# A change to a kernel

A Trainium2 kernel in Tile for eight cores. Each change is traced through the code before it is run; then its result is given, and at the end why.

## The inputs

From the reference program:

~~~python
kernel_name = 'mk_seq_preln_d1_jaxref_r4_4bebd8'
~~~

The reference program's inputs, by name, type and shape, before any split over the cores:

~~~text
L0_attn_x: bfloat16 [4, 2048, 256]
L0_attn_Wq: bfloat16 [256, 128]
L0_attn_bq: bfloat16 [128]
L0_attn_Wk: bfloat16 [256, 128]
L0_attn_bk: bfloat16 [128]
L0_attn_Wv: bfloat16 [256, 128]
L0_attn_bv: bfloat16 [128]
L0_attn_Wa: bfloat16 [256, 1]
L0_attn_ba: bfloat16 [1]
L0_attn_Wb: bfloat16 [256, 1]
L0_attn_bb: bfloat16 [1]
L0_attn_Wg: bfloat16 [256, 128]
L0_attn_bg: bfloat16 [128]
L0_attn_Wo: bfloat16 [128, 256]
L0_attn_bo: bfloat16 [256]
L0_ffn_gamma_x: bfloat16 [256]
L0_ffn_gamma_slot: bfloat16 [256]
L0_ffn_slot_embeds: bfloat16 [8, 128, 256]
L0_ffn_w1: bfloat16 [256, 1024]
L0_ffn_w2: bfloat16 [1024, 256]
~~~

## The kernel

This version passes the check below. Parts that the changes do not touch are left out, as marked.

~~~python
import numpy as np
import ml_dtypes
import concourse.bass as bass
import concourse.tile as tile
from concourse import mybir
from concourse.libnrt import PhysicalAddress, get_dma_mask_from_physical, logical_to_physical_core_id
F32 = mybir.dt.float32
BF = mybir.dt.bfloat16
ACT = mybir.ActivationFunctionType
ALU = mybir.AluOpType
AX = mybir.AxisListType
PIECES = [[0], [1], [2], [3], [4], [5], [6], [7]]
RG = [list(range(8))]
HEAD = 78.0
ZMIN = 1e-33
CORES = ("core_a", "core_b", "hbm")
def input_shard_spec():
    return {
        "L0_attn_x": (("core_a", "core_b"), "hbm", None),
        "L0_ffn_slot_embeds": (CORES, None, None),
    }
def _constants():
    i = np.arange(128)
    ident = (i[:, None] == i[None, :]).astype(np.float32)
    ms = []
    for l in range(6):
        m = 1 << l
        bs, bt = i[:, None] // m, i[None, :] // m
        ms.append(-((bs % 2 == 0) & (bt == bs + 1)).astype(np.float32))
    return np.concatenate([ident] + ms, axis=1).astype(ml_dtypes.bfloat16)
def kernel(tc: tile.TileContext, ins: dict, outs: list) -> None:
    nc = tc.nc
    out = outs[0]
    P = 128
    NT = 8
    x = ins["L0_attn_x"]
    W = {k: ins["L0_attn_W" + k] for k in "qkvabgo"}
    b_ = {k: ins["L0_attn_b" + k] for k in "qkvabgo"}
    cst = nc.inline_tensor(_constants(), name="cst")
    odd = nc.inline_tensor(
        np.tile((np.arange(8) % 2).astype(np.float32)[:, None], (1, 128)), name="oddcore"
    )
    with tc.sbuf_pool(name="sb", bufs=1) as sb:
        ps_cm = tc.psum_pool(name="ps", bufs=1)
        ps, n1, n2 = ps_cm.__enter__(), 4, 2
        def one():
            return ps.tile([P, 512], F32, name="one", tag="one", bufs=n1)
        def oneb():
            return ps.tile([P, 1024], BF, name="oneb", tag="one", bufs=n1)
        def two():
            return ps.tile([P, 1024], F32, name="two", tag="two", bufs=n2)
        def twob():
            return ps.tile([P, 2048], BF, name="twob", tag="two", bufs=n2)
        v4 = lambda p_: p_[:, 0:512].rearrange("p (j t) -> p j t", t=P)
        G = [slice(0, 4), slice(4, 8)]
        xs = sb.tile([P, NT, 256], BF, name="xs")
        xr = x.rearrange("a (j p) d -> p (a j) d", p=P)
        for g in range(4):
            eng = nc.sync if g % 2 == 0 else nc.scalar
            eng.dma_start(out=xs[:, 2 * g:2 * g + 2, :], in_=xr[:, 2 * g:2 * g + 2, :])
        consts = sb.tile([P, 7, P], BF, name="consts")
        cr = cst[:, :].rearrange("p (l t) -> p l t", l=7)
        wq = sb.tile([P, 2, P], BF, name="wq")
        wg = sb.tile([P, 2, P], BF, name="wg")
        wkv = sb.tile([P, 2, 256], BF, name="wkv")
        wab = sb.tile([P, 2, 2], BF, name="wab")
        wo = sb.tile([P, 256], BF, name="wo")
        se = sb.tile([P, 256], BF, name="se")
        w1 = sb.tile([P, 2, 1024], BF, name="w1")
        w2 = sb.tile([P, 8, 256], BF, name="w2")
        bkv = sb.tile([1, 256], BF, name="bkv")
        bo = sb.tile([1, 256], BF, name="bo")
        bob = sb.tile([P, 256], BF, name="bob")
        bcb = sb.tile([P, 4], BF, name="bcb")
        gam = sb.tile([P, 2, 2], BF, name="gam")
        hodd = sb.tile([P, 1], F32, name="hodd")
        row = lambda h: h.rearrange("(a n) -> a n", a=1)
        wr = lambda k: W[k].rearrange("(k p) c -> p k c", p=P)
        nc.sync.dma_start(out=consts[:, 0, :], in_=cr[:, 0, :])
        nc.sync.dma_start(out=wab[:, :, 0:1], in_=wr("a"))
# ... lines 81 to 101 left out
        at_cm = tc.sbuf_pool(name="at", bufs=1)
        at = at_cm.__enter__()
        ones = sb.tile([1, P], BF, name="ones")
        nc.vector.memset(ones[:], 1.0)
        mhalf = sb.tile([P, NT], F32, name="mhalf")
        nc.vector.memset(mhalf[:], -0.5)
        warm = sb.tile([P, 512], BF, name="warm")
        nc.vector.memset(warm[:], 0.0)
        def heat(n):
            pw = one()
            for _ in range(n):
                nc.tensor.matmul(pw[:], warm[:, 0:P], warm[:], start=True, stop=True)
        Xs = [None] + [at.tile([P, NT, P], BF, name=f"X{l}") for l in range(1, 7)]
        for l in range(1, 6):
            nc.vector.memset(Xs[l][:].bitcast(F32), 0.0)
        pin = tc.keep_in_program_order
        order = tc.manual_schedule(
            engines={mybir.EngineType.PE, mybir.EngineType.DVE, mybir.EngineType.Activation, mybir.EngineType.Pool})
        order.__enter__()
        pid = nc.partition_id()
        heat(19)
        def rpow(o, i, c, op):
            nc.gpsimd.tensor_scalar(o, i, c, None, op)
            nc.gpsimd.tensor_tensor(o, o, mhalf[:, 0:o.shape[1]], ALU.pow)
        ia = at.tile([P, NT, P], BF, name="ia")
        nc.scalar.copy(out=ia[:], in_=ident.unsqueeze(1).to_broadcast([P, NT, P]))
        nc.scalar.preload_act_table_set("sigmoid_and_others")
        st = at.tile([P, NT, 6], F32, name="st1")
        mv = at.tile([P, NT, 2], F32, name="mv1")
        rstd = at.tile([P, NT], F32, name="rstd1")
        nmr = at.tile([P, NT], F32, name="nmr1")
        xn = at.tile([P, NT, 256], BF, name="xn")
        xnT = at.tile([P, 2, NT, P], BF, name="xnT")
        bc = sb.tile([P, 4], F32, name="bc")
# ... lines 136 to 144 left out
        def kv_bias():
            for g in range(2):
                pkv.append(two()[:].rearrange("p (c j t) -> p c j t", c=2, t=P))
                for c in range(2):
                    nc.tensor.matmul(pkv[g][:, c], ones[:], bkv[:, c * P:(c + 1) * P].unsqueeze(1).to_broadcast([1, 4, P]),
                                     start=True, stop=False)
        def xnt(g, k):
            e = nc.vector.tensor_copy if k == 0 else nc.scalar.copy
            e(out=xnT[:, k, G[g], :], in_=v4(ptx[g][k]))
        for g in range(2):
            sl = G[g]
            nc.vector.scalar_tensor_tensor(nmr[:, sl], mv[:, sl, 0], -1.0, rstd[:, sl], ALU.mult, ALU.mult)
            for j in range(4 * g, 4 * g + 4):
                if j % 4 != 1:
                    if j == 7:
                        xnt(0, 0)
                    nc.vector.tensor_scalar(xn[:, j, :], xs[:, j, :], mv[:, j, 0:1], rstd[:, j:j + 1],
                                            ALU.subtract, ALU.mult)
                else:
                    nc.scalar.activation(xn[:, j, :], xs[:, j, :], ACT.Identity, bias=nmr[:, j:j + 1], scale=rstd[:, j:j + 1])
            for k in range(2):
# ... lines 166 to 175 left out
        qT = at.tile([P, NT, P], BF, name="qT")
        gT = at.tile([P, NT, P], BF, name="gT")
        arow = at.tile([P, NT, P], F32, name="arow")
        brw = at.tile([P, NT, P], BF, name="brw")
        bcol = at.tile([P, NT], F32, name="bcol")
        a0b = at.tile([1, NT], BF, name="a0b")
        D = at.tile([P, NT, P], BF, name="D")
        Db = at.tile([P, NT, P], BF, name="Db")
        kn = at.tile([P, NT, P], BF, name="kn")
        bv_bk = at.tile([P, NT, 256], BF, name="bvbk")
        kss = at.tile([P, NT], F32, name="kss")
        kri = at.tile([P, NT], F32, name="kri")
        kjunk = at.tile([P, P], BF, name="kjunk")
        qg = at.tile([P, NT, P], BF, name="qg")
        nbg = at.tile([P, NT], F32, name="nbg")
        gC = at.tile([P, NT], F32, name="gC")
        dcol = at.tile([P, NT], F32, name="dcol")
        dk = at.tile([P, NT, P], BF, name="dk")
        gI = at.tile([P, NT, P], BF, name="gI")
        knT = at.tile([P, NT, P], BF, name="knT")
        B = at.tile([P, NT, P], BF, name="B")
        Bl = [at.tile([P, NT, P], BF, name=f"B{l}") for l in range(6)]
        T = at.tile([P, NT, P], BF, name="T")
        R = at.tile([P, NT, P], BF, name="R")
        wm = at.tile([P, 2], F32, name="wm")
        sej = at.tile([P, 256], F32, name="sej")
        xsc = at.tile([P, NT, 256], BF, name="xsc")
        woc = at.tile([P, 256], BF, name="woc")
        seT = sb.tile([P, 2, P], BF, name="seT")
        ssq = at.tile([P, 2], F32, name="ssq")
        sen = at.tile([P, 256], BF, name="sen")
        gcol = at.tile([P, 2], F32, name="gcol")
        gxc = sb.tile([P, 2], F32, name="gxc")
        SL = at.tile([P, 2, 5, P], BF, name="SL")
        MN = at.tile([P, 2, 5, 2, P], BF, name="MN")
        bc4 = lambda c, sl: c[:, sl].unsqueeze(2).to_broadcast([P, 4, P])
        fl = lambda t: t.rearrange("p j t -> p (j t)")
        mk = lambda l: consts[:, 1 + l, :].unsqueeze(1).to_broadcast([P, 4, P])
        def proj(g, kind):
            pp = one()
            for k in range(2):
                if kind in "ab":
                    lhs = wab[:, k, "ab".index(kind):"ab".index(kind) + 1].to_broadcast([P, P])
                else:
                    lhs = (wq if kind == "q" else wg)[:, k, :]
                nc.tensor.matmul(pp[:], lhs, xnT[:, k, G[g], :], start=(k == 0), stop=(k == 1))
            return pp
        def alpha(g):
            sl = G[g]
            pa = proj(g, "a")
            nc.scalar.activation(arow[:, sl, :], v4(pa), ACT.Sigmoid, bias=bc[:, 2:3])
            nc.vector.tensor_copy(out=a0b[0:1, sl], in_=arow[0:1, sl, 0])
            nc.vector.memset(arow[:, sl, 0:1], 0.0)
            nc.vector.tensor_tensor_scan(fl(D[:, sl, :]), fl(arow[:, sl, :]), fl(ia[:, sl, :]), 0.0, ALU.mult, ALU.add)
        def kv(g, c):
            cs = slice(c * P, (c + 1) * P)
            for j in range(4 * g, 4 * g + 4):
                for k in range(2):
                    nc.tensor.matmul(pkv[g][:, c, j % 4, :], xnT[:, k, j, :], wkv[:, k, cs], start=False, stop=(k == 1 and j % 4 == 3))
        def norms(g):
            for j in range(4 * g, 4 * g + 4):
                nc.scalar.activation(kjunk[:], pkv[g][:, 0, j % 4, :], ACT.Square, accum_out=kss[:, j:j + 1])
            rpow(kri[:, G[g]], kss[:, G[g]], 1e-24, ALU.max)
        def keys(g):
            nc.vector.tensor_mul(kn[:, G[g], :], pkv[g][:, 0], bc4(kri, G[g]))
            pt = oneb()
            for j in range(4 * g, 4 * g + 4):
                nc.tensor.transpose(pt[:, (j % 4) * P:(j % 4 + 1) * P], kn[:, j, :], ident)
            return pt
        def keys_t(g, pt):
            nc.vector.tensor_copy(out=knT[:, G[g], :], in_=v4(pt))
            pb2 = one()
            for j in range(4 * g, 4 * g + 4):
                nc.tensor.matmul(pb2[:, (j % 4) * P:(j % 4 + 1) * P], knT[:, j, :], knT[:, j, :], start=True, stop=True)
            return pb2
        def beta(g):
            pb = proj(g, "b")
            nc.scalar.activation(brw[:, G[g], :], v4(pb), ACT.Sigmoid, bias=bc[:, 3:4])
        def gram(g, pb2):
            nc.vector.tensor_mul(B[:, G[g], :], v4(pb2), Db[:, G[g], :])
            nc.vector.tensor_mul(Bl[0][:, G[g], :], B[:, G[g], :], mk(0))
        def level0(g):
            pt = one()
            nc.tensor.matmul(pt[:], ident, ia[:, G[g], :], start=True, stop=False)
            for j in range(4 * g, 4 * g + 4):
                nc.tensor.matmul(pt[:, (j % 4) * P:(j % 4 + 1) * P], Bl[0][:, j, :], ident, start=False, stop=(j % 4 == 3))
            nc.scalar.copy(out=T[:, G[g], :], in_=v4(pt))
        def level0_r(g):
            sl = G[g]
            nc.vector.tensor_mul(Bl[1][:, sl, :], B[:, sl, :], mk(1))
            nc.vector.tensor_add(R[:, sl, :], ia[:, sl, :], Bl[0][:, sl, :])
        def beta_v(js):
            for j in js:
                nc.scalar.activation(bv_bk[:, j, 0:P], pkv[j // 4][:, 1, j % 4, :], ACT.Copy, scale=bcol[:, j:j + 1])
        alpha(0)
        alpha(1)
# ... lines 272 to 311 left out
        def gamma_col():
            pc = one()
            for j in range(NT):
                nc.tensor.matmul(pc[:, j:j + 1], D[0:1, j, :], a0b[0:1, j:j + 1], start=True, stop=True)
            nc.vector.scalar_tensor_tensor(nbg[:], pc[:, 0:NT], -1.0, bcol[:], ALU.mult, ALU.mult)
        def gamma_row(g):
            if g == 0:
                pg.append(two())
                pgv.append(pg[0][:].rearrange("p (j t) -> p j t", t=P))
            for j in range(4 * g, 4 * g + 4):
                nc.tensor.matmul(pg[0][:, j * P:(j + 1) * P], a0b[0:1, j:j + 1].to_broadcast([1, P]), D[0:1, j, :], start=True, stop=True)
            if g == 1:
                nc.vector.tensor_copy(out=gC[:], in_=pgv[0][:, :, P - 1])
        def bk(js):
            for j in js:
                nc.vector.tensor_scalar(bv_bk[:, j, P:256], kn[:, j, :], nbg[:, j:j + 1], None, ALU.mult)
        pqg = {}
        def qg_mm(kind, g, ks=(0, 1)):
            if g == 0 and 0 in ks:
                pqg[kind] = two()
            for k in ks:
                nc.tensor.matmul(pqg[kind][:, 512 * g:512 * g + 512], (wq if kind == "q" else wg)[:, k, :], xnT[:, k, G[g], :],
                                 start=(k == 0), stop=(k == 1))
        def q_out(h):
            nc.scalar.activation(qT[:, 2 * h:2 * h + 2, :], pqg["q"][:, 256 * h:256 * h + 256].rearrange("p (j t) -> p j t", t=P),
                                 ACT.Identity, bias=bc[:, 0:1])
        def g_out(g):
            return nc.scalar.activation(gT[:, G[g], :], v4(pqg["g"][:, 512 * g:512 * g + 512]), ACT.Sigmoid, bias=bc[:, 1:2])
        def q_gamma(g):
            return nc.vector.tensor_mul(qg[:, G[g], :], qT[:, G[g], :], pgv[0][:, G[g], :])
        heat1 = lambda: heat(1)
        def embed_norm():
            nc.scalar.activation(sej[:], se[:], ACT.Square, accum_out=ssq[:, 0:1])
            rpow(ssq[:, 1:2], ssq[:, 0:1], 1e-24, ALU.max)
        def slot_embeds():
            nc.vector.tensor_scalar(sen[:], se[:], ssq[:, 1:2], None, ALU.mult)
            nc.vector.tensor_copy(out=gxc[:], in_=gam[:, 0, :])
            nc.vector.scalar_tensor_tensor(gcol[:], gam[:, 0, :], 16.0, gam[:, 1, :], ALU.mult, ALU.mult)
            pt = oneb()
            for k in range(2):
                nc.tensor.transpose(pt[:, k * P:(k + 1) * P], sen[:, k * P:(k + 1) * P], ident)
            for k in range(2):
                nc.vector.tensor_scalar(seT[:, k, :], pt[:, k * P:(k + 1) * P], gcol[:, k:k + 1], None, ALU.mult)
        def centre(which):
            src, dst = (wo, woc) if which == 0 else (bob, bob)
            nc.scalar.activation(sej[:], src[:], ACT.Copy, scale=-1.0 / 256, accum_out=wm[:, which:which + 1])
            e = nc.gpsimd if which == 0 else nc.vector
            e.tensor_scalar(dst[:], src[:], wm[:, which:which + 1], None, ALU.add)
        def centred(js):
            for j in js:
                nc.vector.scalar_tensor_tensor(xsc[:, j, :], xs[:, j, :], mv[:, j, 0:1], bob[:], ALU.subtract, ALU.add)
        def state_init():
            for g in range(2):
                nc.gpsimd.tensor_mul(gI[:, G[g], :], ia[:, G[g], :], bc4(gC, G[g]))
            nc.gpsimd.memset(SL[:, :, 0, :], 0.0)
            for h in range(2):
                nc.gpsimd.tensor_copy(out=MN[:, h, 0, :, :], in_=ia[:, 0:2, :])
            nc.gpsimd.dma_start(out=hodd[:], in_=odd[bass.ds(pid, 1), :].rearrange("a p -> p a"))
        side = {
            1: ([gamma_col], [lambda: gamma_row(0), lambda: centred((5, 6))]),
            2: ([lambda: gamma_row(1), embed_norm], [state_init, lambda: bk(range(0, 4))]),
            3: ([lambda: qg_mm("q", 0, (0,)), lambda: centre(0)], [lambda: qg_mm("q", 0, (1,)), lambda: bk(range(4, 8)), lambda: centred((7,))]),
            4: ([lambda: q_out(0), lambda: qg_mm("q", 1, (0,))], [lambda: qg_mm("q", 1, (1,)), slot_embeds]),
            5: ([lambda: q_out(1), heat1], [lambda: q_gamma(0)]),
            6: ([], [lambda: q_out(2), lambda: q_out(3), lambda: q_gamma(1)]),
        }
        for l in range(1, 7):
            m = 1 << l
            X = Xs[l]
            def cols(t, j0, j1, par):
                v = t[:, j0:j1, :].rearrange("p j (n two m) -> p (j n) two m", two=2, m=m)
                return v[:, :, par, :]
            def pv(p_):
                return p_[:, 0:256].rearrange("p (n m) -> p n m", m=m)
            def pj(p_, j):
                n = 64 // m
                return pv(p_)[:, (j % 4) * n:(j % 4 + 1) * n, :]
            if l < 6:
                for g in range(2):
                    if l == 1 and g == 1:
                        centre(1)
                        level0(1)
                        heat(1)
                    px = one()
                    for j in range(4 * g, 4 * g + 4):
                        nc.tensor.matmul(pj(px, j), Bl[l][:, j, :], cols(T, j, j + 1, 0), start=True, stop=True)
                    nc.scalar.copy(out=cols(X, 4 * g, 4 * g + 4, 0), in_=pv(px))
                for f in side[l][0]:
                    f()
                for g in range(2):
                    js = range(4 * g, 4 * g + 4)
                    pr = one()
                    for j in js:
                        nc.tensor.matmul(pj(pr, j), X[:, j, :], cols(R, j, j + 1, 1), start=True, stop=True)
                    ptt = one()
                    nc.tensor.matmul(pv(ptt), ident, cols(T, 4 * g, 4 * g + 4, 0), start=True, stop=False)
                    for j in js:
                        nc.tensor.matmul(pj(ptt, j), R[:, j, :], cols(X, j, j + 1, 0), start=False, stop=(j % 4 == 3))
                    nc.scalar.copy(out=cols(T, 4 * g, 4 * g + 4, 0), in_=pv(ptt))
                    nc.vector.tensor_add(cols(R, 4 * g, 4 * g + 4, 1), cols(R, 4 * g, 4 * g + 4, 1), pv(pr))
                for f in side[l][1]:
                    f()
            else:
                H = slice(64, 128)
                for g in range(2):
                    px = one()
                    for j in range(4 * g, 4 * g + 4):
                        nc.tensor.matmul(px[H, (j % 4) * 64:(j % 4 + 1) * 64], B[0:64, j, H], T[0:64, j, 0:64], start=True, stop=True)
                    nc.scalar.activation(X[H, G[g], 0:64], px[H, 0:256].rearrange("p (j t) -> p j t", t=64), ACT.Copy, scale=-1.0)
                for g in range(2):
                    pr = one()
                    for j in range(4 * g, 4 * g + 4):
                        nc.tensor.matmul(pr[0:64, (j % 4) * 64:(j % 4 + 1) * 64], X[H, j, 0:64], R[H, j, H], start=True, stop=True)
                    nc.vector.tensor_copy(out=R[0:64, G[g], H], in_=pr[0:64, 0:256].rearrange("p (j t) -> p j t", t=64))
                for f in side[l][1]:
                    f()
        order.__exit__(None, None, None)
        seTall = sb.tile([P, 8, 2, P], BF, name="seTall")
        with tc.collective(replica_groups=RG, shared_outs=[seTall[:]], sems=1) as cc:
            (r,) = cc.sems
            inc = cc.remote_dma_broadcast_einops(seTall[:], seT[:], remote_sem=r, repeat="R p k f -> S p R k f")
            cc.wait_inc(r, inc, acquire=[seTall[:]])
        uw = at.tile([P, NT, 256], BF, name="uw")
        nwT = at.tile([P, NT, P], BF, name="nwT")
        Pm = at.tile([P, NT, P], BF, name="Pm")
        for h in (0, 2, 1, 3):
            pu = one()
            for jj in range(2):
                j = 2 * h + jj
                nc.tensor.matmul(pu[:, jj * 256:(jj + 1) * 256], R[:, j, :], bv_bk[:, j, :], start=True, stop=True)
            e = nc.scalar.copy if h in (0, 1) else nc.vector.tensor_copy
            e(out=uw[:, 2 * h:2 * h + 2, :], in_=pu[:].rearrange("p (j t) -> p j t", t=256))
        for h in (0, 2, 1, 3):
            pp = one()
            s2 = slice(2 * h, 2 * h + 2)
            nc.tensor.matmul(pp[:, 0:256], ident, gI[:, s2, :], start=True, stop=False)
            for jj in range(2):
                j = 2 * h + jj
                nc.tensor.matmul(pp[:, jj * P:(jj + 1) * P], uw[:, j, P:256], dk[:, j, :], start=False, stop=(jj == 1))
            e = nc.vector.tensor_copy if h in (0, 1) else nc.scalar.copy
            e(out=Pm[:, s2, :], in_=pp[:, 0:256].rearrange("p (j t) -> p j t", t=P))
        Ssend = at.tile([P, P], BF, name="Ssend")
        for c in range(4):
            for h in range(2):
                j = 4 * h + c
                pz = one()
                if c < 3:
                    nc.tensor.matmul(pz[:, P:256], Pm[:, j, :], MN[:, h, c, 0, :], start=True, stop=True)
                nc.tensor.matmul(pz[:, 256:384], MN[:, h, c, 0, :], Pm[:, j, :], start=True, stop=True)
                if c < 3:
                    nc.scalar.copy(out=MN[:, h, c + 1, :, :], in_=pz[:, P:384].rearrange("p (a t) -> p a t", t=P))
                else:
                    nc.scalar.copy(out=MN[:, h, 4, 1, :], in_=pz[:, 256:384])
                ps_ = one()
                nc.tensor.matmul(ps_[:, 0:P], dk[:, j, :], uw[:, j, 0:P], start=True, stop=(c == 0))
                if c > 0:
                    nc.tensor.matmul(ps_[:, 0:P], Pm[:, j, :], SL[:, h, c, :], start=False, stop=not (c == 3 and h == 1))
                if c == 3 and h == 1:
                    nc.tensor.matmul(ps_[:, 0:P], MN[:, 1, 4, 1, :], SL[:, 0, 4, :], start=False, stop=True)
                    nc.vector.tensor_copy(out=Ssend[:], in_=ps_[:, 0:P])
                else:
                    nc.vector.tensor_copy(out=SL[:, h, c + 1, :], in_=ps_[:, 0:P])
        Sall = at.tile([P, 8, P], BF, name="Sall")
        sin = at.tile([P, P], BF, name="sin")
        S4 = at.tile([P, P], BF, name="S4")
        with tc.collective(replica_groups=RG, shared_outs=[Sall[:]], sems=1) as cc:
            (r,) = cc.sems
            inc = cc.remote_dma_broadcast_einops(Sall[:], Ssend[:], remote_sem=r, repeat="R p f -> S p R f")
            cc.wait_inc(r, inc, acquire=[Sall[:]])
        pw = two()
        for g in range(2):
            for j in range(4 * g, 4 * g + 4):
                nc.tensor.matmul(pw[:, j * P:(j + 1) * P], bv_bk[:, j, P:256], R[:, j, :], start=True, stop=True)
            e = nc.vector.tensor_copy if g == 0 else nc.scalar.copy
            e(out=nwT[:, G[g], :], in_=v4(pw[:, 512 * g:512 * g + 512]))
        V1 = at.tile([P, NT, P], BF, name="V1")
        S0 = at.tile([P, NT, P], BF, name="S0")
        UT = at.tile([P, NT, P], BF, name="UT")
        PT = at.tile([P, NT, P], BF, name="PT")
        oT = sb.tile([P, NT, P], BF, name="oT")
        pv1 = two()
        for g in range(2):
            for c in range(4):
                j = 4 * g + c
                nc.tensor.matmul(pv1[:, j * P:(j + 1) * P], MN[:, g, c, 0, :], nwT[:, j, :], start=True, stop=True)
            e = nc.vector.tensor_copy if g == 0 else nc.scalar.copy
            e(out=V1[:, G[g], :], in_=v4(pv1[:, 512 * g:512 * g + 512]))
        order = tc.manual_schedule(engines={mybir.EngineType.PE, mybir.EngineType.DVE, mybir.EngineType.Activation})
        order.__enter__()
        for g in range(2):
            pg1 = one()
            for k in range(2):
                nc.tensor.matmul(pg1[:], wg[:, k, :], xnT[:, k, G[g], :], start=(k == 0), stop=(k == 1))
            nc.scalar.activation(gT[:, G[g], :], v4(pg1), ACT.Sigmoid, bias=bc[:, 1:2])
        p4s = one()
        nc.tensor.matmul(p4s[:, 0:P], ident, SL[:, 0, 4, :], start=True, stop=False)
        pus = [two(), two()]
        for g in range(2):
            for c in range(4):
                j = 4 * g + c
                o = pus[g][:, c * P:(c + 1) * P]
                nc.tensor.matmul(o, bv_bk[:, j, 0:P], R[:, j, :], start=(c == 0), stop=False)
                nc.tensor.matmul(o, SL[:, g, c, :], nwT[:, j, :], start=False, stop=False)
                nc.tensor.matmul(pus[g][:, 512 + c * P:512 + (c + 1) * P], SL[:, g, c, :], ident, start=(c == 0), stop=False)
        def xt_start(o, g, k):
            for j in range(4 * g, 4 * g + 4):
                nc.tensor.matmul(o[:, (j % 4) * P:(j % 4 + 1) * P], xsc[:, j, k * P:(k + 1) * P], ident, start=(j % 4 == 0), stop=False)
        centred(range(0, 5))
        even = (pid // 2) * 2
        nc.vector.tensor_scalar(sin[:], Sall[:, bass.ds(even, 1), :].rearrange("p a f -> p (a f)"), hodd[:], None, ALU.mult)
        junk = sb.tile([P, 1], F32, name="junk")
        nc.scalar.activation(junk[:], ident[:, 0:1], ACT.Exp, scale=0.0)
        nc.tensor.matmul(p4s[:, 0:P], MN[:, 0, 4, 1, :], sin[:], start=False, stop=True)
        nc.vector.tensor_copy(out=S4[:], in_=p4s[:, 0:P])
        st2 = sb.tile([P, NT, 6], F32, name="st2")
        mv2 = sb.tile([P, NT, 2], F32, name="mv2")
        r2 = sb.tile([P, NT], F32, name="r2")
        x1 = sb.tile([P, NT, 256], F32, name="x1")
        xc = sb.tile([P, NT, 256], BF, name="xc")
        xcT = sb.tile([P, 2, NT, P], BF, name="xcT")
        for g in range(2):
            s_ = sin if g == 0 else S4
            nc.tensor.matmul(pus[g][:, 0:512], s_[:], V1[:, G[g], :], start=False, stop=True)
            nc.tensor.matmul(pus[g][:, 512:1024], s_[:], MN[:, g, 0:4, 1, :], start=False, stop=True)
            (nc.vector.tensor_copy if g == 0 else nc.scalar.copy)(out=UT[:, G[g], :], in_=v4(pus[g]))
        for g in range(2):
            nc.scalar.copy(out=S0[:, G[g], :], in_=pus[g][:, 512:1024].rearrange("p (j t) -> p j t", t=P))
        q = lambda p_, j: p_[:, (j % 4) * P:(j % 4 + 1) * P]
        for g in range(2):
            p4 = one()
            for j in range(4 * g, 4 * g + 4):
                nc.tensor.matmul(q(p4, j), UT[:, j, :], qT[:, j, :], start=True, stop=True)
            nc.vector.tensor_mul(PT[:, G[g], :], v4(p4), D[:, G[g], :])
        px = [[one()[:] for k in range(2)], None]
        for k in range(2):
            xt_start(px[0][k], 0, k)
        def xc_start(g):
            t = two()
            for h in range(2):
                nc.tensor.matmul(t[:, 512 * h:512 * h + 512], ident, xsc[:, 4 * g + 2 * h:4 * g + 2 * h + 2, :], start=True, stop=False)
            return t
        for g in range(2):
            p5 = one()
            for j in range(4 * g, 4 * g + 4):
                nc.tensor.matmul(q(p5, j), kn[:, j, :], PT[:, j, :], start=True, stop=False)
                nc.tensor.matmul(q(p5, j), S0[:, j, :], qg[:, j, :], start=False, stop=True)
            nc.vector.tensor_mul(oT[:, G[g], :], v4(p5), gT[:, G[g], :])
        py = [xc_start(0), None]
        def xt_end(g):
            for k in range(2):
                nc.tensor.matmul(px[g][k], woc[:, k * P:(k + 1) * P], oT[:, G[g], :], start=False, stop=True)
            for k in range(2):
                e = nc.vector.tensor_copy if k == 0 else nc.scalar.copy
                e(out=xcT[:, k, G[g], :], in_=v4(px[g][k]))
        def xc_end(g):
            for jj in range(4):
                nc.tensor.matmul(py[g][:, jj * 256:(jj + 1) * 256], oT[:, 4 * g + jj, :], woc[:], start=False, stop=(jj % 2 == 1))
            nc.scalar.copy(out=xc[:, G[g], :], in_=py[g][:].rearrange("p (j t) -> p j t", t=256))
        xt_end(0)
        t = two()
        px[1] = [t[:, 0:512], t[:, 512:1024]]
        for k in range(2):
            xt_start(px[1][k], 1, k)
        xt_end(1)
        xc_end(0)
        py[1] = xc_start(1)
        xc_end(1)
        order.__exit__(None, None, None)
        ps_cm.__exit__(None, None, None)
        ps_cm = tc.psum_pool(name="psb", bufs=1, reuse_waits="tile")
        ps, n1, n2 = ps_cm.__enter__(), 2, 3
        def ln2(g):
            sl = G[g]
            for j in range(4 * g, 4 * g + 4):
                nc.vector.bn_stats(out=st2[:, j, :], in_=xc[:, j, :])
            for j in range(4 * g, 4 * g + 4):
                nc.vector.bn_aggr(out=mv2[:, j, :], in_=st2[:, j, :])
            rpow(r2[:, sl], mv2[:, sl, 1], 3.90625e-32, ALU.max)
        at_cm.__exit__(None, None, None)
        ff_cm = tc.sbuf_pool(name="ff", bufs=1, reuse_waits="tile")
        ff = ff_cm.__enter__()
        E1 = ff.tile([P, NT, 1024], BF, name="E1")
        nm = ff.tile([P, NT], F32, name="nm")
        nm1 = ff.tile([P, NT], F32, name="nm1")
        z1 = ff.tile([P, NT], F32, name="z1")
        xw = ff.tile([P, NT, 257], BF, name="xw")
        wt = ff.tile([P, NT], F32, name="wt")
        wr2 = ff.tile([P, NT], F32, name="wr2")
        cn4 = ff.tile([P, 1], F32, name="cn4")
        cb = ff.tile([P, 1], BF, name="cb")
        cr1 = ff.tile([1, 1], BF, name="cr1")
        cneg = ff.tile([P, 1], F32, name="cneg")
        ET = ff.tile([P, 8, 1024], BF, name="ET")
        with tc.manual_schedule(engines={mybir.EngineType.DVE, mybir.EngineType.Activation}):
            ln2(0)
            for j in range(NT):
                pl = two()
                for k in range(2):
                    for h in range(2):
                        nc.tensor.matmul(pl[:, h * 512:(h + 1) * 512], xcT[:, k, j, :], seTall[:, 4 * h:4 * h + 4, k, :],
                                         start=(k == 0), stop=(k == 1))
                if j == 3:
                    ln2(1)
                nc.vector.tensor_reduce(nm[:, j:j + 1], pl[:], AX.X, ALU.max, negate=True)
                nc.gpsimd.tensor_tensor(nm1[:, j:j + 1], nm[:, j:j + 1], r2[:, j:j + 1], ALU.mult)
# ... lines 617 to 632 left out
        def transpose_e1(j0):
            pt = twob()
            for jj in range(2):
                for e in range(8):
                    o = 1024 * jj + e * P
                    nc.tensor.transpose(pt[:, o:o + P], E1[:, j0 + jj, e * P:(e + 1) * P], ident)
            return pt
        def store_et(pt, j0, copy):
            for jj in range(2):
                j = j0 + jj
                copy(out=ET[:, :, j * P:(j + 1) * P], in_=pt[:, 1024 * jj:1024 * jj + 1024].rearrange("p (e t) -> p e t", t=P))
        for j0 in (0, 2):
            store_et(transpose_e1(j0), j0, nc.scalar.copy)
        stg = ff.tile([P, 8, 260], BF, name="stg")
        rcv = ff.tile([P, 8, 260], BF, name="rcv")
        prc = ff.tile([P, 8, 256], BF, name="prc")
        zs = ff.tile([P, 8], F32, name="zs")
        rz = ff.tile([P, 8], F32, name="rz")
        bad = ff.tile([P, 1], F32, name="bad")
        bad8 = ff.tile([P, 8], F32, name="bad8")
        nc.vector.tensor_copy(out=stg[:, :, 258], in_=cneg[:].to_broadcast([P, 8]))
        for e in range(8):
# ... lines 655 to 659 left out
            if e % 2:
                nc.scalar.activation(stg[:, e, 0:256], pd[:, 0:256], ACT.Copy, scale=rz[:, e:e + 1])
            else:
                nc.vector.tensor_scalar(stg[:, e, 0:256], pd[:, 0:256], rz[:, e:e + 1], None, ALU.mult)
        nc.vector.tensor_copy(out=stg[:, :, 256], in_=zs[:])
# ... lines 665 to 668 left out
        evs = [ff.tile([P, 8, 256], BF, name=f"ev{j}") for j in range(NT)]
        flag = ff.tile([1, 1], mybir.dt.int32, name="flag")
        onec = ff.tile([P, 1], BF, name="onec")
        nc.vector.memset(onec[:], 1.0)
        fsum = ff.tile([P, 1], BF, name="fsum")
        def tail(first):
            hT = ff.tile([P, 8, 512], BF, name="hT", tag="hT")
            stp = ff.tile([P, 4, 256], BF, name="stp", tag="stp")
            with tc.collective(replica_groups=RG, shared_outs=[rcv[:], prc[:]] + [e[:] for e in evs], sems=2 * NT + 4) as cc:
                body(first, hT, stp, cc)
        def body(first, hT, stp, cc):
# ... lines 680 to 684 left out
            if first:
                for h in range(4):
                    pxx = one()
                    nc.tensor.matmul(pxx[:], ident, xs[:, 2 * h:2 * h + 2, :], start=True, stop=False)
                    nc.tensor.matmul(pxx[:].rearrange("p (j t) -> p j t", t=256), ones[:], bo[:].unsqueeze(1).to_broadcast([1, 2, 256]),
                                     start=False, stop=False)
                    for jj in range(2):
                        nc.tensor.matmul(pxx[:, jj * 256:(jj + 1) * 256], oT[:, 2 * h + jj, :], wo[:], start=False, stop=(jj == 1))
                    nc.scalar.copy(out=x1[:, 2 * h:2 * h + 2, :], in_=pxx[:].rearrange("p (j t) -> p j t", t=256))
            pts = [(transpose_e1(j0), j0) for j0 in (4, 6)] if first else []
            with tc.manual_schedule(engines={mybir.EngineType.DVE, mybir.EngineType.Activation}):
                lsv = rcv[:].rearrange("p (b h) f -> p b h f", h=2)
                wgt = ff.tile([P, 4, 2], F32, name="wgt", tag="wgt")
                zz = ff.tile([P, 4, 2], F32, name="zz", tag="zz")
                dc = ff.tile([P, 4], F32, name="dc", tag="dc")
# ... lines 700 to 709 left out
                dg = ff.tile([P, 4, 2, P], BF, name="dg", tag="dg")
                slT = ff.tile([P, 2, 4, P], BF, name="slT", tag="slT")
# ... lines 712 to 714 left out
                for k in range(2):
# ... lines 716 to 720 left out
                    if k == 0:
                        nc.vector.tensor_scalar(slT[:, k, :, :], v4(pm), gxc[:, k:k + 1], None, ALU.mult)
                    else:
                        nc.scalar.activation(slT[:, k, :, :], v4(pm), ACT.Copy, scale=gxc[:, k:k + 1])
                for pt, j0 in pts:
                    store_et(pt, j0, nc.vector.tensor_copy)
            for g in range(2):
                po = one()
                cs = slice(256 * g, 256 * g + 256)
                for i in range(8):
                    ph = two()
                    for k in range(2):
                        nc.tensor.matmul(ph[:, 0:256], w1[:, k, i * P:(i + 1) * P], slT[:, k, 2 * g:2 * g + 2, :],
# ... lines 734 to 739 left out
                nc.vector.tensor_copy(out=stp[:, 2 * g, :], in_=po[:, 0:256])
                nc.scalar.copy(out=stp[:, 2 * g + 1, :], in_=po[:, 256:512])
                for arm in tc.SwitchCoreId([mybir.EngineType.Pool]):
                    rank = arm.logical % 8
                    node = arm.node_id_4
                    phys = lambda r: logical_to_physical_core_id(arm.logical - rank + r, node, trn_type="TRN2")
                    for r in range(4 * g, 4 * g + 4):
                        pa = PhysicalAddress.from_phys(phys(r), node_id=node)
# ... lines 748 to 758 left out
            for pc_ in PIECES:
                for j in pc_:
                    pc = two() if j % 2 else one()
                    for e in range(8):
                        nc.tensor.matmul(pc[:, 0:256], ET[:, e, j * P:(j + 1) * P], prc[:, e, :], start=(e == 0), stop=(e == 7))
                    nc.vector.scalar_tensor_tensor(evs[j][:, 0, :], pc[:, 0:256], z1[:, j:j + 1], x1[:, j, :], ALU.mult, ALU.add)
                for arm in tc.SwitchCoreId([mybir.EngineType.Pool]):
                    rank = arm.logical % 8
                    node = arm.node_id_4
                    root = arm.logical - rank
                    dst = logical_to_physical_core_id(root, node, trn_type="TRN2")
                    phys = lambda r: logical_to_physical_core_id(root + r, node, trn_type="TRN2")
                    sent = sum(bin(get_dma_mask_from_physical(arm.pa.phys, phys(r))).count("1") for r in range(8))
                    if rank:
                        pa = PhysicalAddress.from_phys(dst, node_id=node)
                        for j in pc_:
                            cc.remote_dma(evs[j][:, rank, :], evs[j][:, 0, :], remote_sem=cc.sems[2 * j + rank // 4], local_sem=s_loc, pid=pa.pnc,
                                          routing_id=pa.rid, dma_engine_mask=get_dma_mask_from_physical(arm.pa.phys, dst))
                    else:
                        cc.wait_entry_barrier(synchronizes=[evs[pc_[0]][:, 1:4, :]])
                        for j in pc_:
# ... lines 780 to 789 left out
            with tc.If(pid == 0):
                for j in range(NT):
                    for h in range(2):
                        eng = nc.sync if h == 0 else nc.scalar
                        eng.dma_start(out=ov[j][:, 4 * h:4 * h + 4, :], in_=evs[j][:, 4 * h:4 * h + 4, :])
        tail(True)
        def exact_dispatch():
            xh = ff.tile([P, NT, 256], BF, name="xh")
            for j in range(NT):
                nc.vector.tensor_scalar(xh[:, j, :], xc[:, j, :], r2[:, j:j + 1], None, ALU.mult)
            for k in range(2):
                for g in range(2):
                    pt = oneb()
                    for j in range(4):
                        nc.tensor.transpose(pt[:, j * P:(j + 1) * P], xh[:, 4 * g + j, k * P:(k + 1) * P], ident)
                    nc.vector.tensor_copy(out=xcT[:, k, G[g], :], in_=v4(pt))
            for e in range(8):
                pl = two()
                for h in range(2):
                    for k in range(2):
                        nc.tensor.matmul(pl[:, h * 512:(h + 1) * 512], seTall[:, e, k, :], xcT[:, k, 4 * h:4 * h + 4, :],
                                         start=(k == 0), stop=(k == 1))
                nms = ff.tile([P, 1], F32, name="nms", tag="nms", bufs=2)
# ... lines 813 to 815 left out
                E2T = ff.tile([P, 1024], BF, name="E2T", tag="E2T", bufs=2)
# ... lines 817 to 820 left out
                E2 = ff.tile([P, NT, P], BF, name="E2", tag="E2", bufs=2)
# ... lines 822 to 830 left out
        with tc.If(need > 0):
            exact_dispatch()
            tail(False)
        ff_cm.__exit__(None, None, None)
        ps_cm.__exit__(None, None, None)
~~~

## The check

Each version is built for the chip and then run in the instruction-level simulator with its race detector on. The run must end, and the outputs must be finite and agree with the reference within bounds. A version can fail by a data race, a semaphore race, a deadlock, NaN or inf, wrong values, a read of memory that it has not written, or a refusal by the build. The simulator fills memory that was never written with NaN and refuses most reads of bytes that still belong to an earlier tile. Tile gives a tile its slot at its first write; tiles of one tag take their slots in the order in which the code first writes them, while other ready work may be reordered; a deadlock over slots is found when the kernel is built. The race detector takes semaphore waits and drains, with what follows from them, as order. Queue order serves between TensorE's matmuls and transposes, except in the row-tile case below; on another engine it does not order a compute instruction's write after an earlier compute instruction's read, whatever the distance. It also counts as data races, when nothing orders them, two engines on one PSUM bank and 32-partition quadrant, reads included; two matmuls from different row tiles of one tiling mode into one bank and quadrant; and two Pool instructions in which different Q7 cores both read or both write the same 16 partitions, the cores being counted from each operand's start partition. A wait on an engine's compute instruction covers its earlier compute instructions. Most reads of SBUF or PSUM bytes last written under another tensor's name are refused, padding included.

## Change 1, to the kernel above

~~~diff
--- before.py
+++ after.py
@@ -373,7 +373,7 @@
             3: ([lambda: qg_mm("q", 0, (0,)), lambda: centre(0)], [lambda: qg_mm("q", 0, (1,)), lambda: bk(range(4, 8)), lambda: centred((7,))]),
             4: ([lambda: q_out(0), lambda: qg_mm("q", 1, (0,))], [lambda: qg_mm("q", 1, (1,)), slot_embeds]),
             5: ([lambda: q_out(1), heat1], [lambda: q_gamma(0)]),
-            6: ([], [lambda: q_out(2), lambda: q_out(3), lambda: q_gamma(1)]),
+            6: ([], [lambda: q_out(2), lambda: q_out(3)]),
         }
         for l in range(1, 7):
             m = 1 << l
@@ -431,6 +431,8 @@
             (r,) = cc.sems
             inc = cc.remote_dma_broadcast_einops(seTall[:], seT[:], remote_sem=r, repeat="R p k f -> S p R k f")
             cc.wait_inc(r, inc, acquire=[seTall[:]])
+        order = tc.manual_schedule(engines={mybir.EngineType.PE, mybir.EngineType.DVE, mybir.EngineType.Activation})
+        order.__enter__()
         uw = at.tile([P, NT, 256], BF, name="uw")
         nwT = at.tile([P, NT, P], BF, name="nwT")
         Pm = at.tile([P, NT, P], BF, name="Pm")
@@ -451,6 +453,7 @@
             e = nc.vector.tensor_copy if h in (0, 1) else nc.scalar.copy
             e(out=Pm[:, s2, :], in_=pp[:, 0:256].rearrange("p (j t) -> p j t", t=P))
         Ssend = at.tile([P, P], BF, name="Ssend")
+        pw = two()
         for c in range(4):
             for h in range(2):
                 j = 4 * h + c
@@ -471,6 +474,11 @@
                     nc.vector.tensor_copy(out=Ssend[:], in_=ps_[:, 0:P])
                 else:
                     nc.vector.tensor_copy(out=SL[:, h, c + 1, :], in_=ps_[:, 0:P])
+            if c < 2:
+                for j in range(4 * c, 4 * c + 4):
+                    nc.tensor.matmul(pw[:, j * P:(j + 1) * P], bv_bk[:, j, P:256], R[:, j, :], start=True, stop=True)
+                nc.vector.tensor_copy(out=nwT[:, G[c], :], in_=v4(pw[:, 512 * c:512 * c + 512]))
+        order.__exit__(None, None, None)
         Sall = at.tile([P, 8, P], BF, name="Sall")
         sin = at.tile([P, P], BF, name="sin")
         S4 = at.tile([P, P], BF, name="S4")
@@ -478,26 +486,23 @@
             (r,) = cc.sems
             inc = cc.remote_dma_broadcast_einops(Sall[:], Ssend[:], remote_sem=r, repeat="R p f -> S p R f")
             cc.wait_inc(r, inc, acquire=[Sall[:]])
-        pw = two()
-        for g in range(2):
-            for j in range(4 * g, 4 * g + 4):
-                nc.tensor.matmul(pw[:, j * P:(j + 1) * P], bv_bk[:, j, P:256], R[:, j, :], start=True, stop=True)
-            e = nc.vector.tensor_copy if g == 0 else nc.scalar.copy
-            e(out=nwT[:, G[g], :], in_=v4(pw[:, 512 * g:512 * g + 512]))
         V1 = at.tile([P, NT, P], BF, name="V1")
         S0 = at.tile([P, NT, P], BF, name="S0")
         UT = at.tile([P, NT, P], BF, name="UT")
         PT = at.tile([P, NT, P], BF, name="PT")
         oT = sb.tile([P, NT, P], BF, name="oT")
+        order = tc.manual_schedule(engines={mybir.EngineType.PE, mybir.EngineType.DVE, mybir.EngineType.Activation})
+        order.__enter__()
         pv1 = two()
         for g in range(2):
             for c in range(4):
                 j = 4 * g + c
-                nc.tensor.matmul(pv1[:, j * P:(j + 1) * P], MN[:, g, c, 0, :], nwT[:, j, :], start=True, stop=True)
-            e = nc.vector.tensor_copy if g == 0 else nc.scalar.copy
+                i = nc.tensor.matmul(pv1[:, j * P:(j + 1) * P], MN[:, g, c, 0, :], nwT[:, j, :], start=True, stop=True)
+                if j == 0:
+                    pin(i)
+            e = nc.vector.tensor_copy if g == 1 else nc.scalar.copy
             e(out=V1[:, G[g], :], in_=v4(pv1[:, 512 * g:512 * g + 512]))
-        order = tc.manual_schedule(engines={mybir.EngineType.PE, mybir.EngineType.DVE, mybir.EngineType.Activation})
-        order.__enter__()
+        q_gamma(1)
         for g in range(2):
             pg1 = one()
             for k in range(2):
@@ -516,7 +521,6 @@
         def xt_start(o, g, k):
             for j in range(4 * g, 4 * g + 4):
                 nc.tensor.matmul(o[:, (j % 4) * P:(j % 4 + 1) * P], xsc[:, j, k * P:(k + 1) * P], ident, start=(j % 4 == 0), stop=False)
-        centred(range(0, 5))
         even = (pid // 2) * 2
         nc.vector.tensor_scalar(sin[:], Sall[:, bass.ds(even, 1), :].rearrange("p a f -> p (a f)"), hodd[:], None, ALU.mult)
         junk = sb.tile([P, 1], F32, name="junk")
@@ -532,19 +536,20 @@
         for g in range(2):
             s_ = sin if g == 0 else S4
             nc.tensor.matmul(pus[g][:, 0:512], s_[:], V1[:, G[g], :], start=False, stop=True)
+            (nc.vector.tensor_copy if g == 0 else nc.scalar.copy)(out=UT[:, G[g], :], in_=v4(pus[g]))
+        for g in range(2):
+            s_ = sin if g == 0 else S4
             nc.tensor.matmul(pus[g][:, 512:1024], s_[:], MN[:, g, 0:4, 1, :], start=False, stop=True)
-            (nc.vector.tensor_copy if g == 0 else nc.scalar.copy)(out=UT[:, G[g], :], in_=v4(pus[g]))
-        for g in range(2):
             nc.scalar.copy(out=S0[:, G[g], :], in_=pus[g][:, 512:1024].rearrange("p (j t) -> p j t", t=P))
-        q = lambda p_, j: p_[:, (j % 4) * P:(j % 4 + 1) * P]
-        for g in range(2):
-            p4 = one()
-            for j in range(4 * g, 4 * g + 4):
-                nc.tensor.matmul(q(p4, j), UT[:, j, :], qT[:, j, :], start=True, stop=True)
-            nc.vector.tensor_mul(PT[:, G[g], :], v4(p4), D[:, G[g], :])
         px = [[one()[:] for k in range(2)], None]
         for k in range(2):
             xt_start(px[0][k], 0, k)
+        q = lambda p_, j: p_[:, (j % 4) * P:(j % 4 + 1) * P]
+        for g in range(2):
+            p4 = one()
+            for j in range(4 * g, 4 * g + 4):
+                nc.tensor.matmul(q(p4, j), UT[:, j, :], qT[:, j, :], start=True, stop=True)
+            nc.vector.tensor_mul(PT[:, G[g], :], v4(p4), D[:, G[g], :])
         def xc_start(g):
             t = two()
             for h in range(2):
@@ -568,12 +573,12 @@
                 nc.tensor.matmul(py[g][:, jj * 256:(jj + 1) * 256], oT[:, 4 * g + jj, :], woc[:], start=False, stop=(jj % 2 == 1))
             nc.scalar.copy(out=xc[:, G[g], :], in_=py[g][:].rearrange("p (j t) -> p j t", t=256))
         xt_end(0)
+        xc_end(0)
         t = two()
         px[1] = [t[:, 0:512], t[:, 512:1024]]
         for k in range(2):
             xt_start(px[1][k], 1, k)
         xt_end(1)
-        xc_end(0)
         py[1] = xc_start(1)
         xc_end(1)
         order.__exit__(None, None, None)
~~~

### Trace

1. The hunks in order.
   - Hunk 1 drops `q_gamma(1)` from `side[6]` (DVE, reads `pg[0]` in tag "two", writes half of `qg`).
   - Hunk 2 opens a manual schedule for PE, DVE and Activation after the first collective.
   - Hunk 3 puts `pw = two()` before the state chain.
   - Hunk 4 puts the `nwT` matmuls and copies inside the chain for c = 0 and 1, both copies now on DVE, and closes the schedule before the second collective.
   - Hunk 5 deletes the old `pw` block, opens the next schedule before `pv1`, calls `pin(i)` on the j = 0 matmul, swaps the `V1` copy engines and adds `q_gamma(1)` after them.
   - Hunk 6 deletes `centred(range(0, 5))`.
   - Hunk 7 regroups the `pus` matmuls, the `UT` copies and the `S0` copies, and places `px[0]` with `xt_start` before the `p4` loop.
   - Hunk 8 moves `xc_end(0)` before `t = two()`.

2. Tag "two" has 2 slots of 4 KiB per partition (2 banks each), and tag "one" has 4 of one bank, 8 banks in all. Up to `pus[1]`, the printed first writes in tag "two" run `pkv[0]`, `pkv[1]`, `pg[0]`, `pqg["q"]`, `pw`, `pv1`, `pus[0]`, `pus[1]`. Does the later `q_gamma(1)` lock the slots? `pg[0]` now lives until after `pv1`. `pqg["q"]` is released by `q_out(3)`, which stays in `side[6]`, so `pw` can take that slot. `pw` is released by the second `nwT` copy at c = 1; `pv1` takes the same slot. `q_gamma(1)` then releases `pg[0]`, and the two `V1` copies release `pv1`. `pus[0]` and `pus[1]` come after both. With slots taken from whichever is free, every wait points to earlier work. Strict alternation would send `pw` to the slot of `pg[0]`, whose last reader comes later on DVE; but slots come from a free pool, so no cycle follows from the printed lines.

3. The `pw` values. At c = 0, j runs 0 to 3 and writes columns 0 to 511, bank 0 of the tile; the DVE copy reads `pw[:, 0:512]` into `nwT[:, 0:4]`. At c = 1, j runs 4 to 7, columns 512 to 1023, the second bank. At c = 2 and 3 nothing is added. `bv_bk[:, j, P:256]` comes from `bk(range(0, 4))` and `bk(range(4, 8))` in sides 2 and 3, and `R` was finished at level 6. The inner loop reuses the name `j`, but the outer `h` loop has ended and sets `j` anew on its next trip. Each matmul starts and stops a whole 128-column group, so clearing the bank's bits harms no open sum. The copy of bank 0 can overlap only writes into another bank.

4. `V1`: the ACT copy now takes `pv1[:, 0:512]` and DVE takes the second half. Each is one bank, and `MN[:, g, c, 0, :]` for c from 0 to 3 is written by `state_init` and by the chain. `pin(i)` receives an instruction and touches no data. The operands are PSUM source and SBUF destination, which both engines allow.

5. `q_gamma(1)` reads `qT[:, 4:8]` from `q_out(2)` and `q_out(3)`, and `pgv[0][:, 4:8]` from `gamma_row(1)`. Its first reader is the `p5` loop, far below. One PSUM input and one SBUF input are legal for VectorE.

6. Hunk 6 removes five DVE instructions. Who else writes `xsc[:, 0:5, :]`? The tile is `xsc = at.tile([P, NT, 256], BF, name="xsc")`, and its only printed writer is the body of `centred`, `nc.vector.scalar_tensor_tensor(xsc[:, j, :], ...)`. The remaining calls are `centred((5, 6))` in `side[1]` and `centred((7,))` in `side[3]`. They cover j = 5, 6 and 7. No hunk adds a call for j = 0 to 4.

7. Could a left-out region supply them? Lines 272 to 311 are partly unseen, but they precede the level loop, and `centred` adds `bob` as `centre(1)` leaves it, which runs at level 1, g = 1. The `def centred` line itself also stands after that region, so no call by that name can run there. The left-out lines inside later functions come after the readers in step 8.

8. The readers. `xt_start(px[0][k], 0, k)` runs j = 0, 1, 2, 3: `nc.tensor.matmul(o[:, (j % 4) * P:(j % 4 + 1) * P], xsc[:, j, k * P:(k + 1) * P], ident, ...)`. On its first trip, k = 0 and j = 0, it takes `xsc[:, 0, 0:128]` as stationary operand. `xc_start(0)` reads `xsc[:, 0:2, :]` and `xsc[:, 2:4, :]`; on g = 1, j = 4 is read while 5 to 7 are good. With five of the eight 512-byte rows never written under that name, the first `xt_start` matmul reads uninitialised SBUF. The tile has a slot, thanks to the writes of 5 and 6, so the build has an address to give. No wait is missing; there is simply no producer.

9. Hunk 7 otherwise. The group in bank 0 of `pus[g]` ends at the `V1` matmul, and the one in bank 1 at the `MN` matmul. Splitting the loops keeps both orders, since `S0` reads bank 1 only after its stop. In tag "one", `p4s` is read by the `S4` copy before `px[0]` is needed; two `px` slots stay held while `p4` and `p5` use the other two, and each is released by its DVE multiply.

10. Hunk 8. At `xc_end(0)`, `py[0]` holds one slot of "two", and its start came from `xc_start(0)`. `t` takes the slot freed by the `S0` reads of `pus`. `py[1]` follows after the `xc` copy of `py[0]` or the `xcT` copies of `t`. No wait turns back on itself.

11. Weighing. The missing writer of `xsc` rows 0 to 4 is met on every schedule, at the first `xt_start` matmul. NaN in the sums, and then in `xcT` and `xc`, would be a consequence of that read, so the read ranks first. The slot question of step 2 closes on allocation from the free pool. The forecast is a read of memory never written.

Verdict before the run: it reads memory that it has not written, or goes out of bounds (chance of passing: 3 in 100).

### Result

The version read memory that it had not written, or went out of bounds.

~~~text
concourse.bass_interp.WorkerFailure: Worker process crashed during simulation: 1 (exit code 1), 2 (exit code 1), 3 (exit code 1), 4 (exit code 1), 5 (exit code 1), 6 (exit code 1), 7 (exit code 1), 8 (exit code 1)
Worker 1 raised RuntimeError: Attempt to read data for sbuf tensor xsc_296 (id: 70) accessed memory that's uninitialized
(The other workers' errors are in this exception's `raised`, and on stderr.)
~~~

## Trying a fix

Steps 6 and 8 found this: the message's `xsc` is the tile whose rows 0 to 4 lost `centred(range(0, 5))`. Restoring that call before `even` places it ahead of the first `xt_start`; 296 and id 70 merely label the tensor.

~~~diff
--- before.py
+++ after.py
@@ -522,4 +522,5 @@
             for j in range(4 * g, 4 * g + 4):
                 nc.tensor.matmul(o[:, (j % 4) * P:(j % 4 + 1) * P], xsc[:, j, k * P:(k + 1) * P], ident, start=(j % 4 == 0), stop=False)
+        centred(range(0, 5))
         even = (pid // 2) * 2
         nc.vector.tensor_scalar(sin[:], Sall[:, bass.ds(even, 1), :].rearrange("p a f -> p (a f)"), hodd[:], None, ALU.mult)
~~~

With 5 and 6 from side 1, 7 from side 3 and 0 to 4 here, all eight rows have a writer before their readers. The five DVE instructions read `xs`, `mv` and `bob`, all finished long before, and use no PSUM slot, so they add no cycle. The build had already accepted the new slot order. The remaining risk is a race or a wrong value in the moved blocks that the early crash hid; the bank counts show none. Chance of passing: 88 in 100.

The patched version passed the check.

The run confirms that the missing writer was the fault and that all eight hunks but the sixth pass together; none was tested alone, and the patched version was not run on a chip. The patch cures by taking hunk 6 back whole: on DVE the five row writes again stand ahead of the `sin` multiply. A call in `side[5]`, after `centre(1)` and before the readers, would keep them out of that place; that was not run.

## Why change 1 failed

The deciding rule comes from the check: SBUF that was never written may as a rule not be read by a matmul. It goes by bytes, so good rows elsewhere in the tile do not help. Before the change the deleted call stood ahead of every printed reader. A chip would be harmed too (not run): by the code, the matmuls would multiply whatever bytes SBUF held there, and these feed `xcT` and `xc`, hence the outputs.

The trace in hindsight. The forecast was right, and by the real cause. Steps 6 to 8 decided it. Step 7 calls lines 272 to 311 "partly unseen", but they are left out whole. It ruled out a call of `centred` there by the position of `def centred`, which is printed after them; that no other line there writes all of rows 0 to 4 is borne out by the message. Step 2 closed the slot question by allocation from the free pool, on the printed lines. The patched version takes back hunk 6, leaves the other seven standing and passed, so the doubts over tag "two", `pw` and `q_gamma(1)` are settled for the check, not for the chip.

To carry over. When a change deletes a call that fills part of a tile, list every remaining writer by index and compare it with the indices the readers use; a partly written tile still has a slot, so the build need not object.
